# Rescheduling the last GNN group, routing, tail fills and first loads among the early expert tiles, with a later switch to paired PSUM banks

A Trainium2 kernel in raw Bass, reviewed for correctness before it was run.

## The reference

~~~python
import numpy as np
import jax
import jax.numpy as jnp
def _softmax(x, axis=-1):
    return jax.nn.softmax(x, axis=axis)
def _gelu(x):
    return jax.nn.gelu(x, approximate=True)
def _silu(x):
    return jax.nn.silu(x)
def _sigmoid(x):
    return jax.nn.sigmoid(x)
def _layernorm(x, axis=-1, eps=1e-05):
    m = jnp.mean(x, axis=axis, keepdims=True)
    v = jnp.var(x, axis=axis, keepdims=True)
    return (x - m) / jnp.sqrt(v + eps)
def _scatter_add(tgt, idx, src, axis=0):
    return tgt.at[idx].add(src)
def _segment_sum(src, seg, n):
    return jax.ops.segment_sum(src, seg, n)
kernel_name = 'mk_adj_ffn_d1_adj_r2_1599d5'
def setup_inputs(seed: int=0):
    np.random.seed(seed)
    _w = jnp.asarray
    def _rec_inputs():
        import jax
        import jax.numpy as jnp
        _gk = jax.random.key(seed)
        x = -0.0002928 + 1 * jax.random.normal(jax.random.fold_in(_gk, 1), (8, 1024, 128), jnp.float32)
        _a = jax.random.bernoulli(jax.random.fold_in(_gk, 2), 0.00195312, (8, 1024, 1024))
        _a = jnp.logical_or(_a, jnp.swapaxes(_a, -1, -2))
        _a = jnp.logical_or(_a, jnp.eye(1024, dtype=bool))
        _af = _a.astype(jnp.float32)
        _af = _af * jax.random.uniform(jax.random.fold_in(_gk, 3), (8, 1024, 1024), jnp.float32, 0.05, 1)
        adj = _af
        return (x, adj)
    x, adj = _rec_inputs()
    def _L0_gnn_setup():
        import jax, jax.numpy as jnp
        import numpy as np
        B, N, D, H = (8, 1024, 128, 512)
        RMS_EPS = 1e-06
        def _rmsnorm(h, w, eps=RMS_EPS):
            var = jnp.mean(jnp.square(h), axis=-1, keepdims=True)
            return h * jax.lax.rsqrt(var + eps) * w
        key = jax.random.key(seed)
        ks = jax.random.split(key, 5)
        x = jax.random.normal(ks[0], (B, N, D), dtype=jnp.float32)
        adjacency = jax.random.uniform(ks[1], (B, N, N), dtype=jnp.float32)
        epsilon = jnp.zeros((), dtype=jnp.float32)
        W1 = jax.random.normal(ks[2], (D, H), dtype=jnp.float32) * (1.0 / np.sqrt(D))
        b1 = jnp.zeros((H,), dtype=jnp.float32)
        rms_weight = jnp.ones((H,), dtype=jnp.float32)
        W2 = jax.random.normal(ks[3], (H, D), dtype=jnp.float32) * (1.0 / np.sqrt(H))
        b2 = jnp.zeros((D,), dtype=jnp.float32)
        return {'x': x, 'adjacency': adjacency, 'epsilon': epsilon, 'W1': W1, 'b1': b1, 'rms_weight': rms_weight, 'W2': W2, 'b2': b2}
    _L0_gnn_all = _L0_gnn_setup()
    _L0_gnn_in = {k: v for k, v in _L0_gnn_all.items() if k in ('epsilon', 'W1', 'b1', 'rms_weight', 'W2', 'b2')}
    del _L0_gnn_all
    def _L0_ffn_setup():
        import jax, jax.numpy as jnp
        import numpy as np
        B, S, D, H, E, K = (8, 4096, 128, 512, 8, 2)
        key = jax.random.key(seed)
        ks = jax.random.split(key, 7)
        s_in = 1.0 / np.sqrt(D)
        s_hid = 1.0 / np.sqrt(H)
        return {'x': jax.random.normal(ks[0], (B, S, D), dtype=jnp.float32), 'Wg': jax.random.uniform(ks[1], (E, D), jnp.float32, -s_in, s_in), 'bg': jax.random.uniform(ks[2], (E,), jnp.float32, -s_in, s_in), 'W1': jax.random.uniform(ks[3], (E, H, D), jnp.float32, -s_in, s_in), 'b1': jax.random.uniform(ks[4], (E, H), jnp.float32, -s_in, s_in), 'W2': jax.random.uniform(ks[5], (E, D, H), jnp.float32, -s_hid, s_hid), 'b2': jax.random.uniform(ks[6], (E, D), jnp.float32, -s_hid, s_hid)}
    _L0_ffn_all = _L0_ffn_setup()
    _L0_ffn_in = {k: v for k, v in _L0_ffn_all.items() if k in ('Wg', 'bg', 'W1', 'b1', 'W2', 'b2')}
    del _L0_ffn_all
    return {'x': x, 'adj': adj, 'L0_gnn_epsilon': _L0_gnn_in['epsilon'], 'L0_gnn_W1': _L0_gnn_in['W1'], 'L0_gnn_b1': _L0_gnn_in['b1'], 'L0_gnn_rms_weight': _L0_gnn_in['rms_weight'], 'L0_gnn_W2': _L0_gnn_in['W2'], 'L0_gnn_b2': _L0_gnn_in['b2'], 'L0_ffn_Wg': _L0_ffn_in['Wg'], 'L0_ffn_bg': _L0_ffn_in['bg'], 'L0_ffn_W1': _L0_ffn_in['W1'], 'L0_ffn_b1': _L0_ffn_in['b1'], 'L0_ffn_W2': _L0_ffn_in['W2'], 'L0_ffn_b2': _L0_ffn_in['b2']}
def reference(x, adj, L0_gnn_epsilon, L0_gnn_W1, L0_gnn_b1, L0_gnn_rms_weight, L0_gnn_W2, L0_gnn_b2, L0_ffn_Wg, L0_ffn_bg, L0_ffn_W1, L0_ffn_b1, L0_ffn_W2, L0_ffn_b2):
    import jax
    import jax.numpy as jnp
    def _L0_gnn_ref(x, adjacency, epsilon, W1, b1, rms_weight, W2, b2):
        import jax, jax.numpy as jnp
        import numpy as np
        B, N, D, H = (8, 1024, 128, 512)
        RMS_EPS = 1e-06
        def _rmsnorm(h, w, eps=RMS_EPS):
            var = jnp.mean(jnp.square(h), axis=-1, keepdims=True)
            return h * jax.lax.rsqrt(var + eps) * w
        neighbor_sum = jnp.einsum('bnm,bmd->bnd', adjacency, x)
        agg = epsilon * x + neighbor_sum
        h = jnp.einsum('bnd,dh->bnh', agg, W1) + b1
        h = jax.nn.silu(_rmsnorm(h, rms_weight))
        out = jnp.einsum('bnh,hd->bnd', h, W2) + b2
        return out
    def _L0_ffn_ref(x, Wg, bg, W1, b1, W2, b2):
        import jax, jax.numpy as jnp
        import numpy as np
        B, S, D, H, E, K = (8, 4096, 128, 512, 8, 2)
        gate_scores = jnp.einsum('bsd,ed->bse', x, Wg) + bg
        topk_scores, topk_idx = jax.lax.top_k(gate_scores, K)
        topk_probs = jax.nn.softmax(topk_scores, axis=-1)
        combine = jnp.sum(topk_probs[..., None] * jax.nn.one_hot(topk_idx, E, dtype=x.dtype), axis=-2)
        out = jnp.zeros_like(x)
        for e in range(E):
            h = jax.nn.relu(jnp.einsum('bsd,hd->bsh', x, W1[e]) + b1[e])
            y = jnp.einsum('bsh,dh->bsd', h, W2[e]) + b2[e]
            out = out + combine[..., e:e + 1] * y
        return out
    x = x + _L0_gnn_ref(_layernorm(x, axis=-1), adj, L0_gnn_epsilon, L0_gnn_W1, L0_gnn_b1, L0_gnn_rms_weight, L0_gnn_W2, L0_gnn_b2)
    x = x + _L0_ffn_ref(_layernorm(x, axis=-1), L0_ffn_Wg, L0_ffn_bg, L0_ffn_W1, L0_ffn_b1, L0_ffn_W2, L0_ffn_b2)
    return x
_drawn_inputs = setup_inputs
def setup_inputs(seed=0):
    import zlib
    import numpy as np
    out = dict(_drawn_inputs(seed))
    spreads = {'L0_gnn_b1': (0.0, 0.1), 'L0_gnn_rms_weight': (1.0, 0.2), 'L0_gnn_b2': (0.0, 0.1)}
    factors = {'L0_ffn_b1': 4.563, 'L0_ffn_b2': 3.608}
    for name, (base, spread) in spreads.items():
        noise = np.random.default_rng([zlib.crc32(name.encode()), seed]).standard_normal(out[name].shape)
        drawn = base * np.exp(spread * noise) if base else spread * noise
        out[name] = jnp.asarray(drawn.astype(out[name].dtype))
    for name, factor in factors.items():
        out[name] = (out[name] * factor).astype(out[name].dtype)
    return out
~~~

## The kernel before

This version passed the check below.

Parts that the change does not touch are left out, as marked.

~~~python
from contextlib import ExitStack
import numpy as np
import concourse.bass as bass
from concourse import mybir
FP32 = mybir.dt.float32
FP32R = mybir.dt.float32r
BF16 = mybir.dt.bfloat16
I32 = mybir.dt.int32
ALU = mybir.AluOpType
ACT = mybir.ActivationFunctionType
AX = mybir.AxisListType
P = 128
TILE = 256
def columns_of(widths):
    at, out = 0, {}
    for name, width in widths:
        out[name] = slice(at, at + width)
        at += width
    return out, at
def const_columns(D, H, E):
    return columns_of((("W1", H), ("b1", H), ("W2", H // P * D), ("b2", D), ("bg", E), ("rms", H // P), ("Wg", E),
                       ("eps", 1)))
def build(nc, x, adjT, consts_in, F1T, F2T, biases_in, out):
    B, N, D = x.shape
    E, H = F1T.shape[1:]
    TOK = B * N
    NT = TOK // P
    TPB = N // P
    GT = 4
    GTOK = GT * P
    NG = NT // GT
    GPB = TPB // GT
    assert GPB == 2
    HC = H // P
    J = TILE // P
    NTILE = (2 * TOK + E * (TILE - 1)) // TILE
    MAXT = -(-TOK // TILE)
    R = TOK + TILE
    SPARE = NTILE - -(-2 * TOK // TILE)
    ID, GAP = D, D + 1
    ROW = D + 2
    CB1, CB2 = 0, HC
    BROW = CB2 + D
    WROW = 2 * H + BROW
    BIG = 3.0e38
    NOWHERE = 2 * TOK + TILE
    GE = 13
    EARLY = (2 * GTOK * GE - E * (TILE - 1)) // TILE
    BOTH_PAIRS = 20
    CH = 8
    NTX = -(-NTILE // 4) * 4
    NQ = NTX // 4
    RPT = 16 * J
    MIN_LOW = -(-(2 * TOK - TOK) // TILE)
    MIN_REAL = -(-2 * TOK // TILE)
    NCH = NT // CH
    assert MIN_LOW <= EARLY <= P and BOTH_PAIRS + 4 <= EARLY
    slots = nc.dram_tensor("slots", [E * R + SPARE * TILE, ROW], FP32, kind="Internal").ap()
    parts = nc.dram_tensor("parts", [2 * TOK, D], FP32, kind="Internal").ap()
    ctx = ExitStack()
    with ctx:
        def sb(name, shape, dt=FP32):
            return ctx.enter_context(nc.sbuf_tensor(name, shape, dt))
        def sem(name):
            return ctx.enter_context(nc.semaphore(name))
# ... lines 66 to 72 left out
        hn = sb("hn", [P, GT, H])
        siluT = sb("siluT", [P, HC, GTOK])
        rows = [sb(f"rows{i}", [P, 2, GT, ROW]) for i in range(2)]
        xn2T = sb("xn2T", [P, GTOK])
# ... lines 77 to 157 left out
        flat = [a[:, :, :].rearrange("p a n -> p (a n)") for a in adj_in]
        hT = [flat[1][:, i * HC * TILE:(i + 1) * HC * TILE].rearrange("p (c t) -> p c t", c=HC) for i in range(2)]
        block_of = [flat[1][:, o:o + J * D].rearrange("p (j d) -> p j d", d=D)
                    for o in range(2 * HC * TILE, 2 * HC * TILE + 6 * J * D, J * D)]
        ye, yb = block_of[0:4], block_of[4:6]
        slot = [flat[0][:, i * J * ROW:(i + 1) * J * ROW].rearrange("p (j c) -> p j c", c=ROW) for i in range(8)]
# ... lines 164 to 167 left out
        def bank(name):
            return ctx.enter_context(nc.psum_tensor(name, [P, 512], FP32))
# ... lines 170 to 197 left out
        s_rms = sem("rms_rstd_ready")
        s_hn = sem("hn_first_half_ready")
        s_hna = sem("hn_second_half_ready")
        s_hT = sem("hn_transposed")
# ... lines 202 to 211 left out
        s_xT = sem("xn2_transposed")
        s_xTc = sem("xn2T_ready")
        s_gate = sem("gate_done")
        s_both = sem("choices_ready")
# ... lines 216 to 226 left out
        s_early = sem("early_table_ready")
        s_tail = sem("tail_rows_ready")
        s_table = sem("table_ready")
        s_wTa = sem("W1_high_parts_ready")
# ... lines 231 to 253 left out
        BY_DVE, BY_PE = (0, 1, 2, 4, 5, 6), (3, 7)
        FIRST_HALF = NCH // 2
# ... lines 256 to 266 left out
        low_part_in += [chunk(flat[0][:, 3 * CH * D:4 * CH * D]),
                        chunk(hb[:, :, :].rearrange("p t h -> p (t h)")[:, 0:CH * D])]
        assert TPB == CH and len(low_part_in) == NCH
        def wait(eng, s, v):
            if not (isinstance(v, int) and v <= 0):
                eng.wait_ge(s, v)
        class Order:
# ... lines 274 to 288 left out
        def has(g, lag):
            return not isinstance(g, int) or 0 <= g - lag < NG
        def second_part(eng, step, lag):
            for t in range(NTILE + lag):
                step(t, t % 4)
        def live(t, lag):
            return not isinstance(t, int) or 0 <= t - lag < NTILE
        def added(tiles):
            return tiles * 16 * J
        block = ctx.enter_context(nc.Block())
        def fill_tails(eng, experts):
            for e in experts:
                row = eng.value_load(tail[0:1, e:e + 1], min_val=e * R, max_val=e * R + TOK)
# ... lines 302 to 304 left out
        def _(sp):
# ... lines 306 to 315 left out
            for n in range(SPARE):
                r = E * R + n * TILE
                sp.dma_start(slots[r:r + TILE, :].rearrange("(p j) c -> p j c", j=J),
                             pad_rows[:, :, :]).then_inc(s_pads, 16)
            for g in range(2, NG):
                load_group(g)
                if g == 2:
# ... lines 323 to 326 left out
            def of_table(t):
                of, n = (early_table, t) if t < EARLY else (table, t - EARLY)
                row = sp.value_load(of[n:n + 1, 1:2], min_val=0, max_val=E * R + (SPARE - 1) * TILE)
                return (slots[bass.ds(row, TILE), :],
                        sp.value_load(of[n:n + 1, 0:1], min_val=0, max_val=E - 1))
            def load_rows(t, k, rows_):
                wait(sp, s_eT, t - 3)
                wait(sp, s_ysc[k], added(t // 4 - 1))
                wait(sp, s_share, t - 3)
                if t == 0:
                    for i in range(2):
                        sp.wait_ge(s_scat[i], 16 * 2 * GT * ((GE + 1 - i) // 2))
                    sp.wait_ge(s_mm, NG - 1)
                elif t == EARLY:
                    for i in range(2):
                        sp.wait_ge(s_scat[i], 16 * GT * NG)
                    sp.wait_ge(s_pads, 16 * (SPARE + E))
                sp.dma_start(slot[t % 8][:, :, :], rows_.rearrange("(p j) c -> p j c", j=J)
                             ).then_inc(s_slot[k], 16)
            def load_weights(t, k, expert):
                wait(sp, s_l1, 4 * (t - 3))
                wait(sp, s_reluA, 2 * (t - 3))
                wait(sp, s_reluD, 2 * (t - 3))
                wait(sp, s_yb, t - 3)
                sp.dma_start(wcur[k].bitcast(FP32),
                             expert_w[:, bass.ds(expert, 1), :].rearrange("p o w -> p (o w)").bitcast(FP32)
                             ).then_inc(s_W1cur[k], 16)
            sp.wait_ge(s_early, 1)
            first_tiles = [of_table(t) for t in range(4)]
            for t in range(4):
                load_rows(t, t, first_tiles[t][0])
            sp.wait_ge(s_wTa, E)
            sp.wait_ge(s_wTd, E)
            sp.wait_ge(s_fb, 16)
            for t in range(4):
                load_weights(t, t, first_tiles[t][1])
            def landed_counts(i, least):
                return [sp.value_load(landed[0:1, i, k:k + 1], min_val=RPT * ((least + 3 - k) // 4), max_val=RPT * NQ)
                        for k in range(4)]
            def results_landed(counts_):
                for k in range(4):
                    sp.wait_ge(s_ysc[k], counts_[k])
            def load_high(chunks):
                for n in chunks:
                    sp.dma_start(high_part_in[n], parts_t[:, 1, n * CH:(n + 1) * CH, :]).then_inc(s_high[n], 16)
            counts = []
            def load(t, k):
                if t == NTILE - 1:
                    sp.wait_ge(s_landed, 1)
                    counts.append(landed_counts(0, MIN_LOW))
                if t == EARLY - 4:
                    sp.wait_ge(s_tail, 1)
                    fill_tails(sp, range(0, E // 2))
                if t == EARLY:
                    sp.wait_ge(s_table, 1)
                if t >= 4:
                    rows_, expert = of_table(t)
                    load_rows(t, k, rows_)
                    load_weights(t, k, expert)
            second_part(sp, load, 0)
            results_landed(counts[0])
            for n in range(NCH):
# ... lines 389 to 397 left out
            for n in range(NCH):
                if n in BY_PE:
                    sp.wait_ge(s_sumA, 2 * BY_PE.index(n) + 2)
                else:
                    sp.wait_ge(s_sum, BY_DVE.index(n) + 1)
                sp.dma_start(out_t[:, n], x_all[:, n * CH:(n + 1) * CH, :]).then_inc(s_stored, 16)
            for k in range(4):
# ... lines 405 to 407 left out
        def _(pe):
            pe.wait_ge(s_ident, 1)
            def first_layer(q, tiles, banks=h_bank):
                for j in tiles:
                    wait(pe, s_silu, 4 * q - 3 + j)
                    js = slice(j * P, (j + 1) * P)
                    out_ = banks[j][:, :]
# ... lines 415 to 425 left out
            def transpose_normed(q, bank_):
                pe.wait_ge(s_row1, q + 1)
                if q == NG - 2:
                    pe.wait_ge(s_eTc, 2)
                for j in range(GT):
                    ins = pe.transpose(bank_[:, j * P:(j + 1) * P], rows[q % 2][:, 0, j, 0:D], ident[:, :])
                ins.then_inc(s_xT, 1)
            def gate(q):
                pe.wait_ge(s_xTc, q + 1)
                wait(pe, s_base, q)
                for j in range(GT):
# ... lines 437 to 449 left out
            def second_layer(q, chunks, bank_=ps_y):
                wait(pe, s_x1, q)
                for c in chunks:
                    pe.wait_ge(s_silu, 4 * q + c + 1)
                    for j in range(GT):
                        ins = pe.matmul(bank_[:, j * P:(j + 1) * P], siluT[:, c, j * P:(j + 1) * P], W2s[:, c, :],
                                        start=(c == 0 and j == 0), stop=(c == HC - 1 and j == GT - 1))
                if HC - 1 in chunks:
                    ins.then_inc(s_y, 1)
            def transpose_rows(t, k):
                bank_ = ps_t[1] if t % 2 and (t == 1 or t >= BOTH_PAIRS) else ps_t[0]
                pe.wait_ge(s_slot[k], 16 * (t // 4 + 1))
                if 2 <= t <= BOTH_PAIRS:
                    pe.wait_ge(s_eTc, t)
                else:
# ... lines 465 to 468 left out
            def step(g, par, b):
# ... lines 470 to 495 left out
                if has(g, 1):
                    pe.wait_ge(s_hn, g)
                    pe.wait_ge(s_hna, g)
                    transpose_hidden(g - 1, (0, 1, 2, 3))
                M(6)
# ... lines 501 to 507 left out
                if has(g, 1):
                    second_layer(g - 1, (2, 3))
            first_part(pe, step, NG - 1)
            last = NG - 1
            pe.wait_ge(s_aggh, NG)
            pe.wait_ge(s_x1, last)
            pe.wait_ge(s_base, last - 1)
            first_layer(last, range(GT), (ps_h[0], ps_h[1], ps_y, ps_g))
            ps_1 = [ps_agg[0], ps_h[0], ps_h[1], ps_agg[1]]
            spare_bank = ps_t[1]
            def expert_of(t):
                of_, n = (early_table, t) if t < EARLY else (table, t - EARLY)
                return pe.value_load(of_[n:n + 1, 0:1], min_val=0, max_val=E - 1)
            def of(w, expert):
                return w[:, bass.ds(expert, 1), :].rearrange("p o w -> p (o w)")
            pe.wait_ge(s_early, 1)
            pe.wait_ge(s_F2, 16)
            for t in range(2):
                transpose_rows(t, t)
            def tile(t, k):
                if t == EARLY + 2:
                    pe.wait_ge(s_table, 1)
                if t >= 2 and live(t, 0):
                    transpose_rows(t, k)
                if live(t, 1):
                    u, ku = t - 1, (k - 1) % 4
                    pe.wait_ge(s_eTh, u + 1)
                    pe.wait_ge(s_W1cur[ku], 16 * (u // 4 + 1))
                    for c in range(HC):
                        if u == 0 and c in (1, 2):
                            pe.wait_ge(s_hb, 4 * last + c)
                        wait(pe, s_reluD if c % 2 else s_reluA, 2 * (u - 1) + c // 2 + 1)
                        cs = slice(c * P, (c + 1) * P)
                        pe.matmul(ps_1[c][:, 0:TILE], W1cur[ku][:, 0, cs], xeT_hi[ku % 2], start=True, stop=False)
                        pe.matmul(ps_1[c][:, 0:TILE], W1cur[ku][:, 1, cs], xeT_hi[ku % 2], start=False, stop=False)
                        if c == 0:
                            pe.wait_ge(s_eTc, u + 1)
                        pe.matmul(ps_1[c][:, 0:TILE], W1cur[ku][:, 0, cs], xeT_lo[ku % 2],
                                  start=False, stop=True).then_inc(s_l1, 1)
                if t == 3:
                    transpose_normed(last - 1, spare_bank)
                elif t == 4:
                    pe.wait_ge(s_hb, 4 * last + 4)
                    gate(last - 1)
                    pe.wait_ge(s_hn, NG)
                    pe.wait_ge(s_hna, NG)
                    transpose_hidden(last, (0,), [spare_bank] * HC)
                elif t == 5:
                    pe.wait_ge(s_silu, 4 * last + 2)
                    transpose_hidden(last, (2,), [spare_bank] * HC)
                elif t == 6:
                    rank(last - 1)
                elif t == 12:
                    transpose_normed(last, spare_bank)
                elif t == 13:
                    gate(last)
                elif t == 15:
                    rank(last)
                if live(t, 2):
                    u, ku = t - 2, (k - 2) % 4
                    pe.wait_ge(s_reluA, 2 * u + 2)
                    pe.wait_ge(s_reluD, 2 * u + 2)
                    if u == 0:
                        pe.wait_ge(s_hb, 4 * last + 3)
                    if u == BOTH_PAIRS + 1:
                        pe.wait_ge(s_base, NG)
                    wait(pe, s_yb, u if u <= BOTH_PAIRS else u - 1)
                    bank_ = ps_g if u > BOTH_PAIRS and u % 2 else ps_y
                    expert = expert_of(u)
                    for j in range(J):
                        for c in range(HC):
                            ins = pe.matmul(bank_[:, j * P:(j + 1) * P], hT[ku % 2][:, c, j * P:(j + 1) * P],
                                            of(W2e, expert)[:, c * D:(c + 1) * D],
                                            start=(c == 0), stop=(c == HC - 1))
                    ins.then_inc(s_l2, 1)
                if t == 4:
                    pe.wait_ge(s_silu, 4 * last + 1)
                    transpose_hidden(last, (1,), [spare_bank] * HC)
                elif t == 5:
                    pe.wait_ge(s_silu, 4 * last + 3)
                    transpose_hidden(last, (3,), [spare_bank] * HC)
                elif t == 6:
                    pe.wait_ge(s_silu, 4 * last + 4)
                    second_layer(last, (0, 1), spare_bank)
                elif t == 7:
                    second_layer(last, (2, 3), spare_bank)
            second_part(pe, tile, 2)
            def half_chunk(a, h):
                return a[:, h * (CH // 2):(h + 1) * (CH // 2), :].rearrange("p t d -> p (t d)")
            for i, n in enumerate(BY_PE):
                pe.wait_ge(s_low[n], 16)
                for h in range(2):
                    bank_ = (ps_agg, ps_h)[i][h]
                    pe.matmul(bank_[:, :], ident[:, :], half_chunk(x_all[:, n * CH:(n + 1) * CH, :], h),
# ... lines 602 to 610 left out
        def _(act):
# ... lines 612 to 631 left out
            def scale_hidden(q):
                act.wait_ge(s_rms, q + 1)
                for j in range(GT // 2, GT):
                    ins = act.activation(hn[:, j, :], hb[:, j, :], ACT.Copy, scale=rms_rstd[:, j:j + 1])
                ins.then_inc(s_hna, 1)
            def hidden(q, c):
                if c == 0:
# ... lines 639 to 642 left out
                act.activation(siluT[:, c, :], h_bank[c][:, :], ACT.Silu,
                               scale=rmsT[:, c:c + 1]).then_inc(s_silu, 1)
            def normed(q, bank_):
                act.wait_ge(s_xT, q + 1)
                wait(act, s_gate, q)
                act.activation(xn2T[:, :], bank_[:, :], ACT.Copy).then_inc(s_xTc, 1)
            def second_rows(q):
                act.wait_ge(s_row1, q + 1)
# ... lines 651 to 655 left out
            def step(g, par, b):
                if par == 1 and has(g, -1):
                    normalise(b + 1, 0)
                if has(g, 1):
# ... lines 660 to 665 left out
                if has(g, 1):
                    for c in range(HC):
                        hidden(g - 1, c)
                if par == 1 and has(g, -1):
                    normalise(b + 1, 1)
                act.wait_ge(s_mm, g + 1)
# ... lines 672 to 675 left out
                if 4 <= g < 4 + E:
                    high_weights(g - 4)
            first_part(act, step, NG - 1)
            ps_1 = [ps_agg[0], ps_h[0], ps_h[1], ps_agg[1]]
            spare_bank = ps_t[1]
            last = NG - 1
            def transposed_rows(t, k):
                bank_ = ps_t[1] if t % 2 and (t == 1 or t >= BOTH_PAIRS) else ps_t[0]
                act.wait_ge(s_eT, t + 1)
                wait(act, s_l1, 4 * (t - 1))
                act.activation(xeT_hi[k % 2], bank_[:, 0:TILE], ACT.Copy).then_inc(s_eTh, 1)
            def last_sigmoid(c):
                act.wait_ge(s_hT, 4 * last + c + 1)
                if c == 0:
                    act.wait_ge(s_y, last)
                act.activation(siluT[:, c, :], spare_bank[:, :], ACT.Sigmoid, scale=rmsT[:, c:c + 1]).then_inc(s_sig, 1)
            act.activation(share[0][:, 0:1], zeros[:, 0:1], ACT.Sigmoid).then_inc(s_warm, 1)
            for j in range(2):
                sum_squares(last, j)
            transposed_rows(0, 0)
            transposed_rows(1, 1)
            for j in range(2, GT):
                sum_squares(last, j)
            act.wait_ge(s_warm, 2)
            def tile(t, k):
                if t == 5:
                    last_sigmoid(1)
                elif t == 6:
                    last_sigmoid(3)
                if live(t, 0):
                    if t >= 2:
                        transposed_rows(t, k)
                    act.wait_ge(s_slot[k], 16 * (t // 4 + 1))
                    wait(act, s_ye, t - 3)
                    act.activation(share[k][:, :], slot[t % 8][:, :, GAP], ACT.Sigmoid).then_inc(s_share, 1)
                if live(t, 1):
                    u, ku = t - 1, (k - 1) % 4
                    for c in (0, 2):
                        act.wait_ge(s_l1, 4 * u + c + 1)
                        wait(act, s_l2, u - 1)
                        act.activation(hT[ku % 2][:, c, :], ps_1[c][:, 0:TILE], ACT.Relu,
                                       bias=bcur[ku][:, CB1 + c:CB1 + c + 1]).then_inc(s_reluA, 1)
                if t == 2:
                    scale_hidden(last)
                elif t == 3:
                    normed(last - 1, spare_bank)
                elif t == 4:
                    last_sigmoid(0)
                elif t == 5:
                    last_sigmoid(2)
                elif t == 12:
                    normed(last, spare_bank)
                if live(t, 2):
                    u, ku = t - 2, (k - 2) % 4
                    act.wait_ge(s_share, u + 1)
                    act.wait_ge(s_yb, u + 1)
                    wait(act, s_ysc[ku], added(u // 4))
                    for j in range(J):
                        ins = act.activation(ye[ku][:, j, :], yb[ku % 2][:, j, :], ACT.Copy, scale=share[ku][:, j:j + 1])
                    ins.then_inc(s_ye, 1)
                if t == 5:
                    second_rows(last - 1)
                elif t == 13:
                    second_rows(last)
                elif 20 <= t < 20 + E // 2:
                    if t == 20:
                        act.wait_ge(s_tail, 1)
                    fill_tails(act, (E // 2 + t - 20,))
            second_part(act, tile, 2)
            for i, n in enumerate(BY_PE):
                for h in range(2):
                    t = n * CH + h * (CH // 2)
                    act.wait_ge(s_psum, 2 * i + h + 1)
                    act.activation(x_all[:, t:t + CH // 2, :].rearrange("p t d -> p (t d)"),
                                   (ps_agg, ps_h)[i][h][:, :], ACT.Copy).then_inc(s_sumA, 1)
        @block.gpsimd
        def _(pool):
# ... lines 753 to 776 left out
            for i in range(3):
                pool.iota(t_at[:, i, :, :], [[1, 4], [4, NQ]], base=-EARLY, channel_multiplier=0,
                          allow_small_or_imprecise_dtypes=True)
            pool.iota(upto[:, :, :], [[1, E], [-1, E]], base=0, channel_multiplier=0,
# ... lines 781 to 824 left out
            def rms_factors(q):
                pool.wait_ge(s_ss, 4 * q + 4)
                wait(pool, s_hn, q)
                wait(pool, s_hna, q)
                inv_sqrt(ss[:, :], rms_eps, rms_var[:, :], rms_rstd[:, :], GT, s_rms)
            def step(g, par, b):
                order.step((g + 1) * 6)
                if g == NG - 1:
                    pool.wait_ge(s_dest, g - 2)
                    pool.wait_ge(s_row2, g - 2)
# ... lines 835 to 843 left out
                if has(g, 3):
                    pool.wait_ge(s_dest, g - 2)
                    pool.wait_ge(s_row2, g - 2)
                    scatter_rows(g - 3, 0, (0, 1) if g < NG - 1 else (1,), own_b2)
                if has(g, 1):
                    rms_factors(g - 1)
                if has(g, 3):
                    scatter_rows(g - 3, 0, (2, 3), own_b2)
                    scatter_rows(g - 3, 1, range(GT), own_b2)
                if par == 0 and has(g, -2):
                    pool.wait_ge(s_mv1, b + 2)
                    ln1_factors()
                order.end()
            first_part(pool, step, NG - 1)
            last = NG - 1
            order.step((NG + 1) * 6)
            pool.wait_ge(s_dest, last - 1)
            pool.wait_ge(s_row2, last - 1)
# ... lines 862 to 864 left out
            scatter_rows(last - 2, 1, range(GT))
            def place_of_scatter(n):
                return n // GT, n % GT
            def scatter_results(t, k):
                if live(t, 2):
                    u, ku = t - 2, (k - 2) % 4
                    pool.wait_ge(s_ye, u + 1)
                    pool.sem_inc(s_turn, 1)
                    for j in range(J):
                        pool.indirect_dma_start(
                            out=parts, out_offset=bass.IndirectOffsetOnAxis(ap=goes[u % 8][:, j, :], axis=0),
                            in_=ye[ku][:, j, :], in_offset=None, bounds_check=2 * TOK - 1,
                            oob_is_err=False).then_inc(s_ysc[ku], 16)
                        rest_by_fill()
                if 7 <= t < 23 and t % 2:
                    if t == 7:
                        pool.wait_ge(s_dest, last)
                        pool.wait_ge(s_row2, last)
                    c, j = place_of_scatter((t - 7) // 2)
                    scatter_rows(last - 1, c, (j,))
                elif t == 10:
                    ln2_factors(last)
                elif 22 < t < 39 and t % 2 == 0:
                    if t == 24:
                        pool.wait_ge(s_dest, last + 1)
                        pool.wait_ge(s_row2, last + 1)
                    c, j = place_of_scatter((t - 24) // 2)
                    scatter_rows(last, c, (j,))
            second_part(pool, scatter_results, 2)
        @block.vector
        def _(dve):
            order = Order(dve, s_dve, 40)
            order.step(0)
            def token_tile(t):
                return x_all[:, t, :] if isinstance(t, int) else x_all[:, bass.ds(t, 1), :].rearrange("p o d -> p (o d)")
            def ln1_stats(b, half):
# ... lines 901 to 955 left out
            def scale_hidden(q):
                dve.wait_ge(s_rms, q + 1)
                wait(dve, s_hT, 4 * q)
                for j in range(GT // 2):
                    ins = dve.tensor_scalar(hn[:, j, :], hb[:, j, :], rms_rstd[:, j:j + 1], None, ALU.mult)
                ins.then_inc(s_hn, 1)
            def first_choice(q):
                dve.wait_ge(s_gate, q + 1)
# ... lines 964 to 976 left out
            def places(q):
                dve.wait_ge(s_rank, q + 1)
                if q == NG // 2:
                    dve.tensor_copy(half_cnt[:, :], base[0:1, E - 1:E])
                order.link(dve.tensor_tensor(place[:, :, :], ps_g[:, 0:GT * E].rearrange("p (t e) -> p t e", e=E),
# ... lines 982 to 1017 left out
            def early_tiles():
                table_of(early_table, base0).then_inc(s_early, 1)
                order.link(dve.scalar_tensor_tensor(taken[:, :], t_nt[:, :], float(EARLY), t_end[:, :],
                                                    ALU.add, ALU.subtract))
                order.link(dve.scalar_tensor_tensor(taken[:, :], taken[:, :], 0.0, t_nt[:, :], ALU.max, ALU.min))
# ... lines 1023 to 1026 left out
            def step(g, par, b):
# ... lines 1028 to 1031 left out
                if has(g, 1):
                    add_b1(g - 1, (0, 1))
                if par == 0 and has(g, -2):
                    dve.wait_ge(s_mv1, b + 1)
                    dve.sem_inc(s_turn_dve, 1)
# ... lines 1037 to 1043 left out
                if g == 0:
                    dve.wait_ge(s_W1h, 1)
                    dve.tensor_tensor(W1_lo[:, :], W1_raw, W1_hi[:, :].bitcast(FP32), ALU.subtract).then_inc(s_W1l, 1)
                    dve.tensor_scalar(rmsT, rmsT, float(H) ** 0.5, None, ALU.mult).then_inc(s_rmsw, 1)
                if par == 0 and has(g, -2):
                    ln1_stats(b + 1, 1)
                    dve.wait_ge(s_rs1, b + 1)
# ... lines 1051 to 1072 left out
                order.end()
            first_part(dve, step, NG - 1)
            last = NG - 1
            spare_bank = ps_t[1]
            order.step((NG + 1) * 40)
            def low_of_rows(t, k):
                bank_ = ps_t[1] if t % 2 and (t == 1 or t >= BOTH_PAIRS) else ps_t[0]
                dve.wait_ge(s_eTh, t + 1)
                dve.tensor_tensor(xeT_lo[k % 2], bank_[:, 0:TILE], xeT_hi[k % 2].bitcast(FP32),
                                  ALU.subtract).then_inc(s_eTc, 1)
            def last_silu(c):
                dve.wait_ge(s_sig, c + 1)
                dve.scalar_tensor_tensor(siluT[:, c, :], spare_bank[:, :], rmsT[:, c:c + 1], siluT[:, c, :],
                                         ALU.mult, ALU.mult).then_inc(s_silu, 1)
            add_b1(last, range(GT), (ps_h[0], ps_h[1], ps_y, ps_g))
            low_of_rows(0, 0)
            low_of_rows(1, 1)
            def last_places():
                places(last)
                dve.wait_ge(s_base, NG)
                dve.tensor_copy(tail[:, :], base[0:1, :]).then_inc(s_tail, 1)
            def rest_of_tiles():
                tiles_of(dve.tensor_tensor(t_cnt[:, :], base[:, :], rest0[:, 0:E], ALU.subtract))
# ... lines 1096 to 1099 left out
                order.link(dve.tensor_reduce(half_nt[:, :], half_gt[:, :], AX.X, ALU.add))
                dve.tensor_copy(t_sel[:, 0:2], t_end[0:1, E - 2:E])
                order.link(dve.tensor_tensor(t_sel[:, 2:3], t_end[0:1, E - 2:E - 1], half_nt[:, :], ALU.add))
                order.link(dve.tensor_tensor(t_on[:, :, :, :], t_at[:, :, :, :],
                                             t_sel[:, :, None, None].broadcast_to([1, 3, 4, NQ]), ALU.is_lt))
                order.link(dve.tensor_reduce(t_past[:, :, :], t_on[:, :, :, :], AX.X, ALU.add))
                dve.tensor_scalar(landed[:, :, :], t_past[:, :, :], float(RPT), None, ALU.mult).then_inc(s_landed, 1)
            ps_1 = [ps_agg[0], ps_h[0], ps_h[1], ps_agg[1]]
            def tile(t, k):
                if t == 5:
                    last_silu(1)
                elif t == 6:
                    last_silu(3)
                elif t == 8:
                    add_second_layer(last, spare_bank)
                if t >= 2 and live(t, 0):
                    low_of_rows(t, k)
                if live(t, 1):
                    u, ku = t - 1, (k - 1) % 4
                    for c in (1, 3):
                        dve.wait_ge(s_l1, 4 * u + c + 1)
                        wait(dve, s_l2, u - 1)
                        dve.tensor_scalar(hT[ku % 2][:, c, :], ps_1[c][:, 0:TILE],
                                          bcur[ku][:, CB1 + c:CB1 + c + 1], 0.0,
                                          ALU.add, ALU.max).then_inc(s_reluD, 1)
                if t == 1:
                    ln2_stats(last - 1)
                    ln2_aggregate(last - 1)
                elif t == 2:
                    scale_hidden(last)
                elif t == 4:
                    last_silu(0)
                elif t == 5:
                    last_silu(2)
                if live(t, 2):
                    u, ku = t - 2, (k - 2) % 4
                    bank_ = ps_g if u > BOTH_PAIRS and u % 2 else ps_y
                    dve.wait_ge(s_l2, u + 1)
                    wait(dve, s_ye, u - 1)
                    dve.tensor_tensor(yb[ku % 2][:, :, :], bank_[:, 0:TILE].rearrange("p (j d) -> p j d", d=D),
                                      bcur[ku][:, None, CB2:CB2 + D].broadcast_to([P, J, D]), ALU.add).then_inc(s_yb, 1)
                if t == 2:
                    normed_rows(last - 1)
                elif t == 4:
                    first_choice(last - 1)
                elif t == 5:
                    second_choice(last - 1)
                elif t == 6:
                    places(last - 1)
                elif t == 8:
                    ln2_stats(last)
                    ln2_aggregate(last)
                elif t == 11:
                    normed_rows(last)
                elif t == 13:
                    first_choice(last)
                elif t == 14:
                    second_choice(last)
                elif t == 15:
                    last_places()
                elif t == 17:
                    rest_of_tiles()
                elif t == 18:
                    table_of(table, rest0).then_inc(s_table, 1)
                elif t == 19:
                    count_landed()
            second_part(dve, tile, 2)
            sums = Order(dve, s_dve2, 2)
            def chunk_of(n):
                return x_all[:, n * CH:(n + 1) * CH, :]
            for part in (BY_DVE[:3], BY_DVE[3:]):
                for n in part:
                    dve.wait_ge(s_low[n], 16)
                    ins = dve.tensor_tensor(chunk_of(n), chunk_of(n), low_part_in[n], ALU.add)
# ... lines 1174 to 1178 left out
def host_layout(x, adj, L0_gnn_epsilon, L0_gnn_W1, L0_gnn_b1, L0_gnn_rms_weight, L0_gnn_W2, L0_gnn_b2,
                L0_ffn_Wg, L0_ffn_bg, L0_ffn_W1, L0_ffn_b1, L0_ffn_W2, L0_ffn_b2):
    B, N, D = x.shape
    H, E = L0_gnn_W1.shape[1], L0_ffn_Wg.shape[0]
    HC, T = H // P, N // P
# ... lines 1184 to 1189 left out
    consts[:, at["b1"]] = every(L0_gnn_b1)
    consts[:, at["W2"]] = L0_gnn_W2.reshape(HC, P, D).transpose(1, 0, 2).reshape(P, HC * D)
    consts[:, at["b2"]] = every(L0_gnn_b2)
    consts[:, at["bg"]] = every(L0_ffn_bg)
    consts[:, at["rms"]] = L0_gnn_rms_weight.reshape(HC, P).T
    consts[:, at["Wg"]] = L0_ffn_Wg.T
    consts[:, at["eps"]] = every(L0_gnn_epsilon)
    F1T = L0_ffn_W1.transpose(2, 0, 1)
    F2T = L0_ffn_W2.reshape(E, D, HC, P).transpose(3, 0, 2, 1).reshape(P, E, HC * D)
    biases = np.empty((P, E, HC + D), x.dtype)
    biases[:, :, 0:HC] = L0_ffn_b1.reshape(E, HC, P).transpose(2, 0, 1)
    biases[:, :, HC:] = L0_ffn_b2[None]
    return {"x": x, "adjT": adjT, "consts": consts, "F1T": F1T, "F2T": F2T, "biases": biases}
def kernel(**inputs):
# ... lines 1204 to 1207 left out
    for name, a in host_layout(**{k: np.asarray(v) for k, v in inputs.items()}).items():
        a = np.ascontiguousarray(a)
        arrays[f"in_{name}"] = a
        args.append(nc.dram_tensor(f"in_{name}", a.shape, mybir.dt.from_np(a.dtype), kind="ExternalInput").ap())
    shape = inputs["x"].shape
    tokens = shape[0] * shape[1]
    args.append(nc.dram_tensor("out_0", (tokens, shape[2]), FP32, kind="ExternalOutput").ap())
# ... lines 1215 to 1218 left out
~~~

## The change

The change spreads the leftover work of the last two token groups more evenly over the first expert tiles, with one hidden chunk per tile for transpose, sigmoid and SiLU. Gate, rank, placement and row scatters move to later trips. `BOTH_PAIRS` rises from 20 to 23 so that the second pair of PSUM banks is taken up only after the later `rank(last)`. The SP queue issues the first two weight loads before the row loads, tail fills go out one per second tile, and the PE loads the expert index ahead of the tile's matmuls.

~~~diff
--- before.py
+++ after.py
@@ -45,9 +45,9 @@
     BIG = 3.0e38
     NOWHERE = 2 * TOK + TILE
     GE = 13
     EARLY = (2 * GTOK * GE - E * (TILE - 1)) // TILE
-    BOTH_PAIRS = 20
+    BOTH_PAIRS = 23
     CH = 8
     NTX = -(-NTILE // 4) * 4
     NQ = NTX // 4
     RPT = 16 * J
@@ -352,14 +352,16 @@
                              expert_w[:, bass.ds(expert, 1), :].rearrange("p o w -> p (o w)").bitcast(FP32)
                              ).then_inc(s_W1cur[k], 16)
             sp.wait_ge(s_early, 1)
             first_tiles = [of_table(t) for t in range(4)]
-            for t in range(4):
-                load_rows(t, t, first_tiles[t][0])
             sp.wait_ge(s_wTa, E)
             sp.wait_ge(s_wTd, E)
             sp.wait_ge(s_fb, 16)
+            for t in range(2):
+                load_weights(t, t, first_tiles[t][1])
             for t in range(4):
+                load_rows(t, t, first_tiles[t][0])
+            for t in range(2, 4):
                 load_weights(t, t, first_tiles[t][1])
             def landed_counts(i, least):
                 return [sp.value_load(landed[0:1, i, k:k + 1], min_val=RPT * ((least + 3 - k) // 4), max_val=RPT * NQ)
                         for k in range(4)]
@@ -373,11 +375,12 @@
             def load(t, k):
                 if t == NTILE - 1:
                     sp.wait_ge(s_landed, 1)
                     counts.append(landed_counts(0, MIN_LOW))
-                if t == EARLY - 4:
-                    sp.wait_ge(s_tail, 1)
-                    fill_tails(sp, range(0, E // 2))
+                if 30 <= t < 30 + E and t % 2 == 0:
+                    if t == 30:
+                        sp.wait_ge(s_tail, 1)
+                    fill_tails(sp, ((t - 30) // 2,))
                 if t == EARLY:
                     sp.wait_ge(s_table, 1)
                 if t >= 4:
                     rows_, expert = of_table(t)
@@ -526,8 +529,10 @@
                 transpose_rows(t, t)
             def tile(t, k):
                 if t == EARLY + 2:
                     pe.wait_ge(s_table, 1)
+                if live(t, 2):
+                    expert = expert_of(t - 2)
                 if t >= 2 and live(t, 0):
                     transpose_rows(t, k)
                 if live(t, 1):
                     u, ku = t - 1, (k - 1) % 4
@@ -545,24 +550,18 @@
                         pe.matmul(ps_1[c][:, 0:TILE], W1cur[ku][:, 0, cs], xeT_lo[ku % 2],
                                   start=False, stop=True).then_inc(s_l1, 1)
                 if t == 3:
                     transpose_normed(last - 1, spare_bank)
-                elif t == 4:
+                elif t == 5:
                     pe.wait_ge(s_hb, 4 * last + 4)
                     gate(last - 1)
-                    pe.wait_ge(s_hn, NG)
-                    pe.wait_ge(s_hna, NG)
-                    transpose_hidden(last, (0,), [spare_bank] * HC)
-                elif t == 5:
-                    pe.wait_ge(s_silu, 4 * last + 2)
-                    transpose_hidden(last, (2,), [spare_bank] * HC)
-                elif t == 6:
+                elif t == 7:
                     rank(last - 1)
-                elif t == 12:
+                elif t == 14:
                     transpose_normed(last, spare_bank)
-                elif t == 13:
+                elif t == 15:
                     gate(last)
-                elif t == 15:
+                elif t == 18:
                     rank(last)
                 if live(t, 2):
                     u, ku = t - 2, (k - 2) % 4
                     pe.wait_ge(s_reluA, 2 * u + 2)
@@ -572,25 +571,25 @@
                     if u == BOTH_PAIRS + 1:
                         pe.wait_ge(s_base, NG)
                     wait(pe, s_yb, u if u <= BOTH_PAIRS else u - 1)
                     bank_ = ps_g if u > BOTH_PAIRS and u % 2 else ps_y
-                    expert = expert_of(u)
                     for j in range(J):
                         for c in range(HC):
                             ins = pe.matmul(bank_[:, j * P:(j + 1) * P], hT[ku % 2][:, c, j * P:(j + 1) * P],
                                             of(W2e, expert)[:, c * D:(c + 1) * D],
                                             start=(c == 0), stop=(c == HC - 1))
                     ins.then_inc(s_l2, 1)
-                if t == 4:
-                    pe.wait_ge(s_silu, 4 * last + 1)
-                    transpose_hidden(last, (1,), [spare_bank] * HC)
-                elif t == 5:
-                    pe.wait_ge(s_silu, 4 * last + 3)
-                    transpose_hidden(last, (3,), [spare_bank] * HC)
-                elif t == 6:
+                if 4 <= t < 8:
+                    if t == 4:
+                        pe.wait_ge(s_xTc, last)
+                        pe.wait_ge(s_hn, NG)
+                        pe.wait_ge(s_hna, NG)
+                    pe.wait_ge(s_silu, 4 * last + t - 4)
+                    transpose_hidden(last, (t - 4,), [spare_bank] * HC)
+                elif t == 8:
                     pe.wait_ge(s_silu, 4 * last + 4)
                     second_layer(last, (0, 1), spare_bank)
-                elif t == 7:
+                elif t == 9:
                     second_layer(last, (2, 3), spare_bank)
             second_part(pe, tile, 2)
             def half_chunk(a, h):
                 return a[:, h * (CH // 2):(h + 1) * (CH // 2), :].rearrange("p t d -> p (t d)")
@@ -697,12 +696,10 @@
             for j in range(2, GT):
                 sum_squares(last, j)
             act.wait_ge(s_warm, 2)
             def tile(t, k):
-                if t == 5:
-                    last_sigmoid(1)
-                elif t == 6:
-                    last_sigmoid(3)
+                if 5 <= t < 9:
+                    last_sigmoid(t - 5)
                 if live(t, 0):
                     if t >= 2:
                         transposed_rows(t, k)
                     act.wait_ge(s_slot[k], 16 * (t // 4 + 1))
@@ -718,13 +715,9 @@
                 if t == 2:
                     scale_hidden(last)
                 elif t == 3:
                     normed(last - 1, spare_bank)
-                elif t == 4:
-                    last_sigmoid(0)
-                elif t == 5:
-                    last_sigmoid(2)
-                elif t == 12:
+                elif t == 14:
                     normed(last, spare_bank)
                 if live(t, 2):
                     u, ku = t - 2, (k - 2) % 4
                     act.wait_ge(s_share, u + 1)
@@ -734,14 +727,14 @@
                         ins = act.activation(ye[ku][:, j, :], yb[ku % 2][:, j, :], ACT.Copy, scale=share[ku][:, j:j + 1])
                     ins.then_inc(s_ye, 1)
                 if t == 5:
                     second_rows(last - 1)
-                elif t == 13:
+                elif t == 15:
                     second_rows(last)
-                elif 20 <= t < 20 + E // 2:
-                    if t == 20:
+                elif 24 <= t < 24 + E and t % 2 == 0:
+                    if t == 24:
                         act.wait_ge(s_tail, 1)
-                    fill_tails(act, (E // 2 + t - 20,))
+                    fill_tails(act, (E // 2 + (t - 24) // 2,))
             second_part(act, tile, 2)
             for i, n in enumerate(BY_PE):
                 for h in range(2):
                     t = n * CH + h * (CH // 2)
@@ -875,21 +868,21 @@
                             out=parts, out_offset=bass.IndirectOffsetOnAxis(ap=goes[u % 8][:, j, :], axis=0),
                             in_=ye[ku][:, j, :], in_offset=None, bounds_check=2 * TOK - 1,
                             oob_is_err=False).then_inc(s_ysc[ku], 16)
                         rest_by_fill()
-                if 7 <= t < 23 and t % 2:
-                    if t == 7:
+                if t in (8, 10, 14, 16, 18, 20, 22, 24):
+                    if t == 8:
                         pool.wait_ge(s_dest, last)
                         pool.wait_ge(s_row2, last)
-                    c, j = place_of_scatter((t - 7) // 2)
+                    c, j = place_of_scatter((8, 10, 14, 16, 18, 20, 22, 24).index(t))
                     scatter_rows(last - 1, c, (j,))
-                elif t == 10:
+                elif t == 11:
                     ln2_factors(last)
-                elif 22 < t < 39 and t % 2 == 0:
-                    if t == 24:
+                elif 25 <= t < 41 and t % 2:
+                    if t == 25:
                         pool.wait_ge(s_dest, last + 1)
                         pool.wait_ge(s_row2, last + 1)
-                    c, j = place_of_scatter((t - 24) // 2)
+                    c, j = place_of_scatter((t - 25) // 2)
                     scatter_rows(last, c, (j,))
             second_part(pool, scatter_results, 2)
         @block.vector
         def _(dve):
@@ -1105,13 +1098,11 @@
                 order.link(dve.tensor_reduce(t_past[:, :, :], t_on[:, :, :, :], AX.X, ALU.add))
                 dve.tensor_scalar(landed[:, :, :], t_past[:, :, :], float(RPT), None, ALU.mult).then_inc(s_landed, 1)
             ps_1 = [ps_agg[0], ps_h[0], ps_h[1], ps_agg[1]]
             def tile(t, k):
-                if t == 5:
-                    last_silu(1)
-                elif t == 6:
-                    last_silu(3)
-                elif t == 8:
+                if 5 <= t < 9:
+                    last_silu(t - 5)
+                elif t == 10:
                     add_second_layer(last, spare_bank)
                 if t >= 2 and live(t, 0):
                     low_of_rows(t, k)
                 if live(t, 1):
@@ -1126,12 +1117,8 @@
                     ln2_stats(last - 1)
                     ln2_aggregate(last - 1)
                 elif t == 2:
                     scale_hidden(last)
-                elif t == 4:
-                    last_silu(0)
-                elif t == 5:
-                    last_silu(2)
                 if live(t, 2):
                     u, ku = t - 2, (k - 2) % 4
                     bank_ = ps_g if u > BOTH_PAIRS and u % 2 else ps_y
                     dve.wait_ge(s_l2, u + 1)
@@ -1139,30 +1126,30 @@
                     dve.tensor_tensor(yb[ku % 2][:, :, :], bank_[:, 0:TILE].rearrange("p (j d) -> p j d", d=D),
                                       bcur[ku][:, None, CB2:CB2 + D].broadcast_to([P, J, D]), ALU.add).then_inc(s_yb, 1)
                 if t == 2:
                     normed_rows(last - 1)
-                elif t == 4:
+                elif t == 5:
                     first_choice(last - 1)
-                elif t == 5:
+                elif t == 6:
                     second_choice(last - 1)
-                elif t == 6:
+                elif t == 7:
                     places(last - 1)
-                elif t == 8:
+                elif t == 10:
                     ln2_stats(last)
                     ln2_aggregate(last)
-                elif t == 11:
+                elif t == 13:
                     normed_rows(last)
-                elif t == 13:
+                elif t == 15:
                     first_choice(last)
-                elif t == 14:
+                elif t == 16:
                     second_choice(last)
-                elif t == 15:
+                elif t == 18:
                     last_places()
-                elif t == 17:
+                elif t == 20:
                     rest_of_tiles()
-                elif t == 18:
+                elif t == 21:
                     table_of(table, rest0).then_inc(s_table, 1)
-                elif t == 19:
+                elif t == 22:
                     count_landed()
             second_part(dve, tile, 2)
             sums = Order(dve, s_dve2, 2)
             def chunk_of(n):
~~~

## The check

The check is the build for the chip, then a run in the instruction-level simulator with its race detector on. The run must end, and the outputs must be finite and agree with the reference within bounds. The ways it can end:

A. it passes
B. a data race: two accesses to the same memory (SBUF, PSUM or DRAM) that nothing orders, a PSUM bank conflict among them
C. a semaphore race: a wait that different increments can meet, or an increment or clear that is not ordered with a wait and can change what the wait sees
D. deadlock or hang: instructions wait on each other for ever, whether the build finds the cycle, the simulator stops, or the run times out
E. NaN or inf turns up in an output or on the way
F. wrong values: finite, but they differ from the reference by more than the check allows
G. a read of memory that was never written or still holds another tile's data, or an access out of bounds
H. the build refuses the kernel: no space, an operand or instruction that the hardware rules do not allow, or a check of the builder such as low-precision accumulation
I. the chip stops the program with an error

## The review, before the run

Constants: NG = 16, last = 15, NTILE = 71, SPARE = 7, EARLY = 44. The assertion `BOTH_PAIRS + 4 <= EARLY` reads 27 <= 44 and holds.

**Second-layer bank `ps_y` (least trusted).** The PE writes tile u's second layer in trip u+2. DVE reads it in its own trip u+2 and increments `s_yb`. The bank is `ps_g if u > BOTH_PAIRS and u % 2 else ps_y`. The release wait is `wait(pe, s_yb, u if u <= BOTH_PAIRS else u - 1)`. The weaker wait is sound only if tile u-1 used the other bank.

- With 20: u=20 uses `ps_y`, u=21 uses `ps_g`, and u=22 uses `ps_y` after `s_yb >= 21`, so tile 20 has been read.
- With 23: u=23 fails `u > 23` and uses `ps_y`. u=24 is even and also uses `ps_y`, but waits only for `s_yb >= 23`, which covers tiles 0 to 22. DVE's read of tile 23 is the 24th increment.

Other waits could order the two, so each was followed to PE trip 26, before the matmuls of u=24:

- `s_reluD >= 50` comes from DVE trip 25's ReLU, which precedes the `yb` add for tile 23 in that trip.
- `s_eTc >= 26` comes from `low_of_rows(25)`, earlier still in DVE trip 25.
- `s_reluA >= 50` and `s_eTh >= 26` come from ACT trip 25 before its `ye` for tile 23. ACT has by then seen only `s_yb >= 23`.
- `s_W1cur[1]` for tile 25 carries SP's `s_yb >= 22`. `load_rows(26)` comes before SP's wait for 23.
- `s_base >= NG` is from routing, long before.

None implies `s_yb >= 24`. The PE's `start=True` matmul into `ps_y[:, 0:128]` is therefore unordered with DVE's read of the same columns. It is also an unordered write and read of one PSUM bank and quadrant, which the Trainium skill's PSUM page lists as a collision. In time, the twelve first-layer matmuls of tile 25 usually let DVE finish first, so values may come out right. A happens-before detector should still report it.

**Row-transpose banks.** These use `t >= BOTH_PAIRS`, so t=23 takes `ps_t[1]` after `s_eTc >= 23`. t=24 takes `ps_t[0]`, whose last user, tile 22, is covered if the elided else branch waits for t-1. The odd constant is harmless here.

**Spare bank `ps_t[1]`.** PE trip 4 adds `s_xTc >= last` before `transpose_hidden(last, (0,))`. Each next chunk waits for the previous SiLU through `s_silu`. `second_layer` in trip 8 waits for `4 * last + 4`. `transpose_normed(last)` in trip 14 follows DVE's trip-10 read through `s_row1`. Safe.

**Cycles.** Hidden chunk c runs at the end of PE trip 4+c, then at the start of ACT and DVE trip 5+c; the next chunk waits at the end of PE trip 5+c. Gate 5, choices 5 and 6, rank and places 7 go forward, as do 15, 15/16, 18, 18 for the last group. LN2 goes DVE 10, Pool 11, DVE 13, PE 14. No cycle.

**Counts.** Pool's tuple has eight entries, and 25 to 39 odd gives eight more. ACT fills experts 4–7 at 24, 26, 28, 30; SP fills 0–3 at 30, 32, 34, 36. All precede SP's `16 * (SPARE + E)` wait at 44. Safe.

**Expert index.** Trip 46 waits for `s_table` before `expert_of(44)`; trip 45 still reads the early table. Safe.

**First loads.** `load_weights(0)` and `(1)` now precede `load_rows(0)`'s waits on `s_scat` and `s_mm`. Their sources stay covered by `s_wTa`, `s_wTd` and `s_fb`. The storage of `wcur` is elided; if it shared a first-part buffer, that would be another race.

**`ps_g`.** First second-layer use is u=25, after `s_base >= NG` at u=24. Safe.

Shapes, dtypes and numerics are unchanged.

Chances: A 6%, B 86%, C 1%, D 2%, E 1%, F 2%, G 1%, H 1%, I 0%.

Forecast: B

## The result

The version failed with a data race.

~~~text
PsumBankConflict: PSUM bank conflict (core 0): PE WRITE(ps_y) and the earlier DVE READ(ps_y) both use PSUM bank 6, partitions 0-31, and nothing orders them: the earlier instruction is DVE instruction #989 and engine PE is only synchronized with DVE instructions through #988. Two engines may not access one 2048-byte PSUM bank within the same 32-partition quadrant at the same time, reads included and whether or not their bytes overlap (here partitions 0-127 on DVE and 0-127 on PE): the bank is one single-ported RAM per partition and the hardware does not arbitrate. On trn2 the NEFF runs to completion and NRT reports TRAINIUM_NC_ERROR_TYPE_PSUM_COLLISION (NRT_EXEC_COMPLETED_WITH_ERR, code 1004), a colliding read can return corrupted data and a colliding Activation or DVE write is mostly dropped; measured for every pairing of a PE write, an Activation read or write and a DVE read or write in one block, clean across quadrants and across banks. Order the two with a semaphore wait, or put them on different banks. (neuron-cc's scheduler fences such pairs, in a pass concourse does not run; Tile serializes the accesses to each PSUM bank.)
Prior Instruction I-14480 : DVE TensorTensor wait:S[ye_ready]>=22 out=[dt.float32@adj_in1_set+3328:[[4096, 128], [1, 256]]] in=[dt.float32@ps_y_set:[[512, 128], [1, 256]], dt.float32@wcur3_set+1028:[[1156, 128], [0, 2], [1, 128]]] op=AluOpType.add  update:S[biased_result_ready]++1
Current Instruction I-5979 :  PE Matmult out=[dt.float32@ps_y_set:[[512, 128], [1, 128]]] in=[dt.float32@W2e_set:R[PE_tmp_5977][[4096, 128], [1, 128]], dt.float32@adj_in1_set:[[4096, 128], [1, 128]]] start_tensor_calc=True stop_tensor_calc=False tile_size=(128, 128) tile_position=(0, 0) 
~~~

## The repair

A later version passed the same check. Against the failing version:

~~~diff
--- before.py
+++ after.py
@@ -40,19 +40,19 @@
     ID, GAP = D, D + 1
     ROW = D + 2
     CB1, CB2 = 0, HC
     BROW = CB2 + D
     WROW = 2 * H + BROW
     BIG = 3.0e38
     NOWHERE = 2 * TOK + TILE
     GE = 13
     EARLY = (2 * GTOK * GE - E * (TILE - 1)) // TILE
-    BOTH_PAIRS = 23
+    BOTH_PAIRS = 24
     CH = 8
     NTX = -(-NTILE // 4) * 4
     NQ = NTX // 4
     RPT = 16 * J
     MIN_LOW = -(-(2 * TOK - TOK) // TILE)
     MIN_REAL = -(-2 * TOK // TILE)
     NCH = NT // CH
     assert MIN_LOW <= EARLY <= P and BOTH_PAIRS + 4 <= EARLY
     slots = nc.dram_tensor("slots", [E * R + SPARE * TILE, ROW], FP32, kind="Internal").ap()
~~~

## Why

**The fault.** The change sets `BOTH_PAIRS = 23`, while three lines together need an even value. The bank is `ps_g if u > BOTH_PAIRS and u % 2 else ps_y`. The PE waits with `wait(pe, s_yb, u if u <= BOTH_PAIRS else u - 1)`. DVE reads the bank and increments `s_yb` once per tile, so the read of tile u is increment u+1.

The weaker wait, `u - 1`, covers tiles 0 to u-2. It is enough only if tile u-1 used the other bank. That holds from the first tile past `BOTH_PAIRS` only if that tile is odd.

- With 20, tile 20 uses `ps_y`, tile 21 uses `ps_g`, and tile 22 returns to `ps_y` after `s_yb >= 21`. Tile 20 has then been read.
- With 23, tile 23 fails `u > BOTH_PAIRS` and uses `ps_y`. Tile 24 is even and also uses `ps_y`, but waits only for `s_yb >= 23`. The read of tile 23 is increment 24.

**The message.** Tile 24's second layer runs in PE trip 26, and tile 23's bias add in DVE trip 25. The prior instruction waits for `S[ye_ready]>=22`, which is `wait(dve, s_ye, u - 1)` with u = 23. It takes its bias from `wcur3_set` (23 % 4 = 3). It writes `adj_in1_set+3328`, which is `yb[1]` (2048 + 5·256). The PE matmul starts a group in `ps_y` and reads `adj_in1_set` at offset 0, which is `hT[0]`; this fits tile 24.

"Only synchronized with DVE instructions through #988" also fits. In DVE trip 25 the ReLU with c = 3 stands directly before the add. The PE's wait for `s_reluD` at `2 * u + 2` = 50 covers that ReLU and stops there. That #988 is this ReLU is inferred from code order.

**The repair.** Its single line, `BOTH_PAIRS = 24`, is the cure.

- Tile 24 satisfies `u <= BOTH_PAIRS`, so it waits for `s_yb >= 24`, after the read of tile 23.
- Tile 25 is the first to use `ps_g`, in the same trip as the wait for `s_base` at `BOTH_PAIRS + 1`.
- Tile 26 returns to `ps_y` after `s_yb >= 25`, which covers tile 24. Tile 27 uses `ps_g` after `s_yb >= 26`, which covers tile 25.

The repair adds a true semaphore order between the read and the next write, so it does not merely silence the detector.

The same constant also moves the row-transpose switch, `t >= BOTH_PAIRS`, so tile 23 goes back to `ps_t[0]`. Nothing in the message concerns that bank.

**Lines with no part in it.** The moved hidden chunks, gate, rank, places, scatters and tail fills, the new order of first loads and the early `expert_of` all stand unchanged in the version that passed.

**Not settled.** Whether 20 or 22 would pass with the new schedule was not run. An alternative that keeps 23 is to give the tile at `BOTH_PAIRS + 1` the strong wait when it is even; this too was not run. The run also does not show whether the values would have come out wrong.

## On a chip

It would be a real hazard: the Trainium skill's PSUM page says the hardware does not arbitrate a TensorE write against a VectorE read in one bank and quadrant, raises `PSUM_COLLISION`, ends the run with status 1004 and mostly gives the reader wrong data. Whether the two accesses would overlap in time for this one tile is shown by nothing above.

## The review in hindsight

The review named the cause, the tile pair and the letter. The step that decided it was working the bank choice and the wait together at the switch: "u=24 is even and also uses `ps_y`, but waits only for `s_yb >= 23`". It then followed the other waits it listed up to PE trip 26 and found that none reaches tile 23's read. The `s_reluD >= 50` item matches the tool's "only synchronized with DVE instructions through #988".

One remark is too generous: "the twelve first-layer matmuls of tile 25 usually let DVE finish first". The c = 3 group of tile 25 itself waits for `s_reluD` at `2 * (u - 1) + c // 2 + 1` = 50. That is the ReLU directly in front of DVE's add. When that wait is the binding one, only three first-layer matmuls of 256 columns stand between the ReLU and the colliding write, so the margin in time is thinner than stated. This did not affect the forecast.

## What to carry to other kernels

When a constant sets the point at which a kernel goes from one PSUM bank to two alternating ones, write out bank and wait value for the last tile before it and the first three after it. Unless some other wait orders the two, a wait one step weaker can be sound only if the previous tile used the other bank, so where the weaker wait starts at the same tile as the alternation, a choice by parity also constrains the parity of the switch point. Waits on neighbouring instructions of the reading engine do not help if they stop one instruction short of the read.
